# Kernel start-up: order of the first image load, the identity load and the zero fills

A Trainium2 kernel in raw Bass, reviewed for correctness before it was run.

## The reference

~~~python
import numpy as np
import jax
import jax.numpy as jnp
def _softmax(x, axis=-1):
    return jax.nn.softmax(x, axis=axis)
def _gelu(x):
    return jax.nn.gelu(x, approximate=True)
def _silu(x):
    return jax.nn.silu(x)
def _sigmoid(x):
    return jax.nn.sigmoid(x)
def _layernorm(x, axis=-1, eps=1e-05):
    m = jnp.mean(x, axis=axis, keepdims=True)
    v = jnp.var(x, axis=axis, keepdims=True)
    return (x - m) / jnp.sqrt(v + eps)
def _scatter_add(tgt, idx, src, axis=0):
    return tgt.at[idx].add(src)
def _segment_sum(src, seg, n):
    return jax.ops.segment_sum(src, seg, n)
kernel_name = 'mk_metaformer_d2_conv_nhwc256_r4_5b2418'
def setup_inputs(seed: int=0):
    np.random.seed(seed)
    _w = jnp.asarray
    def _rec_inputs():
        import jax
        import jax.numpy as jnp
        _gk = jax.random.key(seed)
        x = -0.0002023 + 1 * jax.random.normal(jax.random.fold_in(_gk, 1), (8, 56, 56, 64), jnp.float32)
        return x
    x = _rec_inputs()
    def _L0_conv_setup():
        import jax, jax.numpy as jnp
        import numpy as np
        GAMMA = 2.0
        EPS = 1e-12
        key = jax.random.key(seed)
        k1, k2 = jax.random.split(key)
        B, H, W_, C = (8, 56, 56, 64)
        x = jax.random.normal(k1, (B, H, W_, C), dtype=jnp.float32)
        W = jax.random.normal(k2, (C, C), dtype=jnp.float32) * 0.05
        return {'x': x, 'W': W}
    _L0_conv_all = _L0_conv_setup()
    _L0_conv_in = {k: v for k, v in _L0_conv_all.items() if k in ('W',)}
    del _L0_conv_all
    def _L0_ffn_setup():
        import jax, jax.numpy as jnp
        import numpy as np
        D_MODEL = 64
        N_EXPERTS = 16
        HIDDEN = 128
        SCALE = 0.02
        key = jax.random.key(seed)
        ks = jax.random.split(key, 5)
        x = jax.random.normal(ks[0], (4, 2048, D_MODEL), dtype=jnp.float32)
        gate_w = jax.random.normal(ks[1], (D_MODEL, N_EXPERTS), dtype=jnp.float32) * SCALE
        gate_b = jnp.zeros((N_EXPERTS,), dtype=jnp.float32)
        w1 = jax.random.normal(ks[2], (N_EXPERTS, D_MODEL, HIDDEN), dtype=jnp.float32) * SCALE
        w2 = jax.random.normal(ks[3], (N_EXPERTS, D_MODEL, HIDDEN), dtype=jnp.float32) * SCALE
        w3 = jax.random.normal(ks[4], (N_EXPERTS, HIDDEN, D_MODEL), dtype=jnp.float32) * SCALE
        return {'x': x, 'gate_w': gate_w, 'gate_b': gate_b, 'w1': w1, 'w2': w2, 'w3': w3}
    _L0_ffn_all = _L0_ffn_setup()
    _L0_ffn_in = {k: v for k, v in _L0_ffn_all.items() if k in ('gate_w', 'gate_b', 'w1', 'w2', 'w3')}
    del _L0_ffn_all
    def _L1_conv_setup():
        import jax, jax.numpy as jnp
        import numpy as np
        from jax import lax
        K_SIZE = 3
        STRIDE = 1
        PADDING = 1
        def _dcnv2(x, offset_w, offset_b, dcn_weight):
            k, stride, padding = (K_SIZE, STRIDE, PADDING)
            N, H, W, C = x.shape
            kk = k * k
            om = lax.conv_general_dilated(x, offset_w, window_strides=(stride, stride), padding='SAME', dimension_numbers=('NHWC', 'HWIO', 'NHWC')) + offset_b
            offset = om[..., :2 * kk]
            mask = jax.nn.sigmoid(om[..., 2 * kk:])
            oH = (H + 2 * padding - (k - 1)) // stride
            oW = (W + 2 * padding - (k - 1)) // stride
            pad_x = jnp.pad(x, ((0, 0), (padding, padding + 1), (padding, padding + 1), (0, 0)))
            base_y = jnp.arange(oH, dtype=x.dtype) * stride + padding
            base_x = jnp.arange(oW, dtype=x.dtype) * stride + padding
            kr = jnp.arange(k, dtype=x.dtype) - (k - 1) / 2.0
            inner_y = jnp.repeat(kr, k)
            inner_x = jnp.tile(kr, k)
            off_yx = offset.reshape(N, oH, oW, kk, 2)
            pos_y = base_y[None, :, None, None] + inner_y[None, None, None, :] + off_yx[..., 0]
            pos_x = base_x[None, None, :, None] + inner_x[None, None, None, :] + off_yx[..., 1]
            pos_y = jnp.clip(pos_y, 0.0, H + 2 * padding - 1.0)
            pos_x = jnp.clip(pos_x, 0.0, W + 2 * padding - 1.0)
            y1 = jnp.floor(pos_y)
            x1 = jnp.floor(pos_x)
            y1i = y1.astype(jnp.int32)
            x1i = x1.astype(jnp.int32)
            y2i = y1i + 1
            x2i = x1i + 1
            gather = jax.vmap(lambda px, yi, xi: px[yi, xi])
            v1 = gather(pad_x, y1i, x1i)
            v2 = gather(pad_x, y1i, x2i)
            v3 = gather(pad_x, y2i, x1i)
            v4 = gather(pad_x, y2i, x2i)
            lh = (pos_y - y1)[..., None]
            lw = (pos_x - x1)[..., None]
            hh = 1.0 - lh
            hw = 1.0 - lw
            value = (hh * hw * v1 + hh * lw * v2 + lh * hw * v3 + lh * lw * v4) * mask[..., None]
            value = jnp.transpose(value, (0, 1, 2, 4, 3)).reshape(N, oH, oW, C * kk)
            w = jnp.transpose(dcn_weight, (1, 2, 3, 0)).reshape(C * kk, -1)
            return jnp.einsum('nhwc,cf->nhwf', value, w)
        key = jax.random.key(seed)
        k1, k2, k3 = jax.random.split(key, 3)
        x = jax.random.normal(k1, (4, 16, 16, 64), dtype=jnp.float32)
        offset_w = jax.random.normal(k2, (3, 3, 64, 27), dtype=jnp.float32) * 0.01
        offset_b = jnp.zeros((1, 1, 1, 27), dtype=jnp.float32)
        dcn_weight = jax.random.normal(k3, (64, 64, 3, 3), dtype=jnp.float32) * 0.02
        return {'x': x, 'offset_w': offset_w, 'offset_b': offset_b, 'dcn_weight': dcn_weight}
    _L1_conv_all = _L1_conv_setup()
    _L1_conv_in = {k: v for k, v in _L1_conv_all.items() if k in ('offset_w', 'offset_b', 'dcn_weight')}
    del _L1_conv_all
    def _L1_ffn_setup():
        import jax, jax.numpy as jnp
        import numpy as np
        B, S, D = (8, 1024, 64)
        H = 4 * D
        CAPACITY = 0.5
        key = jax.random.key(seed)
        ks = jax.random.split(key, 6)
        x = jax.random.normal(ks[0], (B, S, D), dtype=jnp.float32)
        attention_mask = jnp.zeros((B, 1, 1, S), dtype=jnp.float32)
        wr = jax.random.normal(ks[1], (D, 1), dtype=jnp.float32) * 0.02
        br = jnp.zeros((1,), dtype=jnp.float32)
        w1 = jax.random.normal(ks[2], (D, H), dtype=jnp.float32) * 0.02
        b1 = jnp.zeros((H,), dtype=jnp.float32)
        w2 = jax.random.normal(ks[3], (H, D), dtype=jnp.float32) * 0.02
        b2 = jnp.zeros((D,), dtype=jnp.float32)
        return {'x': x, 'attention_mask': attention_mask, 'wr': wr, 'br': br, 'w1': w1, 'b1': b1, 'w2': w2, 'b2': b2}
    _L1_ffn_all = _L1_ffn_setup()
    _L1_ffn_in = {k: v for k, v in _L1_ffn_all.items() if k in ('attention_mask', 'wr', 'br', 'w1', 'b1', 'w2', 'b2')}
    del _L1_ffn_all
    return {'x': x, 'L0_conv_W': _L0_conv_in['W'], 'L0_ffn_gate_w': _L0_ffn_in['gate_w'], 'L0_ffn_gate_b': _L0_ffn_in['gate_b'], 'L0_ffn_w1': _L0_ffn_in['w1'], 'L0_ffn_w2': _L0_ffn_in['w2'], 'L0_ffn_w3': _L0_ffn_in['w3'], 'L1_conv_offset_w': _L1_conv_in['offset_w'], 'L1_conv_offset_b': _L1_conv_in['offset_b'], 'L1_conv_dcn_weight': _L1_conv_in['dcn_weight'], 'L1_ffn_attention_mask': _L1_ffn_in['attention_mask'], 'L1_ffn_wr': _L1_ffn_in['wr'], 'L1_ffn_br': _L1_ffn_in['br'], 'L1_ffn_w1': _L1_ffn_in['w1'], 'L1_ffn_b1': _L1_ffn_in['b1'], 'L1_ffn_w2': _L1_ffn_in['w2'], 'L1_ffn_b2': _L1_ffn_in['b2']}
def reference(x, L0_conv_W, L0_ffn_gate_w, L0_ffn_gate_b, L0_ffn_w1, L0_ffn_w2, L0_ffn_w3, L1_conv_offset_w, L1_conv_offset_b, L1_conv_dcn_weight, L1_ffn_attention_mask, L1_ffn_wr, L1_ffn_br, L1_ffn_w1, L1_ffn_b1, L1_ffn_w2, L1_ffn_b2):
    import jax
    import jax.numpy as jnp
    def _L0_conv_ref(x, W):
        import jax, jax.numpy as jnp
        import numpy as np
        GAMMA = 2.0
        EPS = 1e-12
        B, H, Wd, C = x.shape
        hw = H * Wd
        t = jnp.einsum('bhwc,cd->bhwd', x, W).reshape(B, hw, C)
        xf = x.reshape(B, hw, C)
        inv_norm = jax.lax.rsqrt(jnp.maximum(jnp.sum(xf * xf, axis=-1, keepdims=True), EPS))
        xn = xf * inv_norm
        sim = jnp.einsum('bic,bjc->bij', xn, xn)
        sim = jnp.power(jax.nn.relu(sim), GAMMA)
        y = jnp.einsum('bij,bjc->bic', sim, t)
        return y.reshape(B, H, Wd, C)
    def _L0_ffn_ref(x, gate_w, gate_b, w1, w2, w3):
        import jax, jax.numpy as jnp
        import numpy as np
        D_MODEL = 64
        N_EXPERTS = 16
        HIDDEN = 128
        SCALE = 0.02
        n_experts = w1.shape[0]
        logits = jnp.einsum('bsd,de->bse', x, gate_w) + gate_b
        probs = jax.nn.softmax(logits, axis=-1)
        top_probs, top_idx = jax.lax.top_k(probs, 2)
        top_probs = top_probs / jnp.sum(top_probs, axis=-1, keepdims=True)
        dispatch = jnp.sum(jax.nn.one_hot(top_idx, n_experts, dtype=x.dtype) * top_probs[..., None], axis=-2)
        h1 = jnp.einsum('bsd,edh->bseh', x, w1)
        h2 = jnp.einsum('bsd,edh->bseh', x, w2)
        hidden = jax.nn.silu(h1) * h2
        expert_out = jnp.einsum('bseh,eho->bseo', hidden, w3)
        return jnp.einsum('bseo,bse->bso', expert_out, dispatch)
    def _L1_conv_ref(x, offset_w, offset_b, dcn_weight):
        import jax, jax.numpy as jnp
        import numpy as np
        from jax import lax
        K_SIZE = 3
        STRIDE = 1
        PADDING = 1
        def _dcnv2(x, offset_w, offset_b, dcn_weight):
            k, stride, padding = (K_SIZE, STRIDE, PADDING)
            N, H, W, C = x.shape
            kk = k * k
            om = lax.conv_general_dilated(x, offset_w, window_strides=(stride, stride), padding='SAME', dimension_numbers=('NHWC', 'HWIO', 'NHWC')) + offset_b
            offset = om[..., :2 * kk]
            mask = jax.nn.sigmoid(om[..., 2 * kk:])
            oH = (H + 2 * padding - (k - 1)) // stride
            oW = (W + 2 * padding - (k - 1)) // stride
            pad_x = jnp.pad(x, ((0, 0), (padding, padding + 1), (padding, padding + 1), (0, 0)))
            base_y = jnp.arange(oH, dtype=x.dtype) * stride + padding
            base_x = jnp.arange(oW, dtype=x.dtype) * stride + padding
            kr = jnp.arange(k, dtype=x.dtype) - (k - 1) / 2.0
            inner_y = jnp.repeat(kr, k)
            inner_x = jnp.tile(kr, k)
            off_yx = offset.reshape(N, oH, oW, kk, 2)
            pos_y = base_y[None, :, None, None] + inner_y[None, None, None, :] + off_yx[..., 0]
            pos_x = base_x[None, None, :, None] + inner_x[None, None, None, :] + off_yx[..., 1]
            pos_y = jnp.clip(pos_y, 0.0, H + 2 * padding - 1.0)
            pos_x = jnp.clip(pos_x, 0.0, W + 2 * padding - 1.0)
            y1 = jnp.floor(pos_y)
            x1 = jnp.floor(pos_x)
            y1i = y1.astype(jnp.int32)
            x1i = x1.astype(jnp.int32)
            y2i = y1i + 1
            x2i = x1i + 1
            gather = jax.vmap(lambda px, yi, xi: px[yi, xi])
            v1 = gather(pad_x, y1i, x1i)
            v2 = gather(pad_x, y1i, x2i)
            v3 = gather(pad_x, y2i, x1i)
            v4 = gather(pad_x, y2i, x2i)
            lh = (pos_y - y1)[..., None]
            lw = (pos_x - x1)[..., None]
            hh = 1.0 - lh
            hw = 1.0 - lw
            value = (hh * hw * v1 + hh * lw * v2 + lh * hw * v3 + lh * lw * v4) * mask[..., None]
            value = jnp.transpose(value, (0, 1, 2, 4, 3)).reshape(N, oH, oW, C * kk)
            w = jnp.transpose(dcn_weight, (1, 2, 3, 0)).reshape(C * kk, -1)
            return jnp.einsum('nhwc,cf->nhwf', value, w)
        return _dcnv2(x, offset_w, offset_b, dcn_weight)
    def _L1_ffn_ref(x, attention_mask, wr, br, w1, b1, w2, b2):
        import jax, jax.numpy as jnp
        import numpy as np
        B, S, D = (8, 1024, 64)
        H = 4 * D
        CAPACITY = 0.5
        b, s, d = x.shape
        weights = (jnp.einsum('bsd,do->bso', x, wr) + br)[..., 0]
        k = max(1, int(CAPACITY * s))
        kk = k - 1 if k > 1 else 1
        _, idx = jax.lax.top_k(weights, k)
        sel_idx = idx[:, :kk]
        sel = jnp.take_along_axis(x, sel_idx[:, :, None], axis=1)
        h = jax.nn.gelu(jnp.einsum('bkd,dh->bkh', sel, w1) + b1)
        y = jnp.einsum('bkh,hd->bkd', h, w2) + b2
        w_sel = jnp.take_along_axis(weights, sel_idx, axis=1)
        y = y * w_sel[..., None]
        batch_idx = jnp.arange(b)[:, None]
        processed = jnp.zeros_like(x).at[batch_idx, sel_idx].set(y)
        return processed + x
    def _gn(v, G=32, eps=1e-05):
        B_, H_, W_, C_ = v.shape
        g = v.reshape(B_, H_, W_, G, C_ // G)
        m = jnp.mean(g, axis=(1, 2, 4), keepdims=True)
        s = jnp.var(g, axis=(1, 2, 4), keepdims=True)
        return ((g - m) / jnp.sqrt(s + eps)).reshape(v.shape)
    def _ln_c(v, eps=1e-06):
        m = jnp.mean(v, axis=-1, keepdims=True)
        s = jnp.var(v, axis=-1, keepdims=True)
        return (v - m) / jnp.sqrt(s + eps)
    def _ln_t(v, eps=1e-05):
        m = jnp.mean(v, axis=-1, keepdims=True)
        s = jnp.var(v, axis=-1, keepdims=True)
        return (v - m) / jnp.sqrt(s + eps)
    def _to_tokens(v):
        B_, H_, W_, C_ = v.shape
        return v.reshape(B_, H_ * W_, C_)
    def _from_tokens(t, like):
        return t.reshape(like.shape)
    x = x + _L0_conv_ref(_ln_c(x), L0_conv_W)
    t = _to_tokens(x)
    t = t + _L0_ffn_ref(_ln_t(t), L0_ffn_gate_w, L0_ffn_gate_b, L0_ffn_w1, L0_ffn_w2, L0_ffn_w3)
    x = _from_tokens(t, x)
    x = x + _L1_conv_ref(_ln_c(x), L1_conv_offset_w, L1_conv_offset_b, L1_conv_dcn_weight)
    t = _to_tokens(x)
    t = t + _L1_ffn_ref(_ln_t(t), L1_ffn_attention_mask, L1_ffn_wr, L1_ffn_br, L1_ffn_w1, L1_ffn_b1, L1_ffn_w2, L1_ffn_b2)
    x = _from_tokens(t, x)
    return x
_drawn_inputs = setup_inputs
def setup_inputs(seed=0):
    import zlib
    import numpy as np
    out = dict(_drawn_inputs(seed))
    spreads = {'L0_ffn_gate_b': (0.0, 0.8),
     'L1_conv_offset_b': (0.0, 0.482),
     'L1_ffn_b1': (0.0, 0.8),
     'L1_ffn_b2': (0.0, 0.8)}
    factors = {'L0_ffn_gate_w': 8.0,
     'L0_ffn_w1': 8.0,
     'L0_ffn_w2': 8.0,
     'L0_ffn_w3': 8.0,
     'L1_ffn_wr': 8.0,
     'L1_ffn_w1': 8.0,
     'L1_ffn_w2': 8.0}
    for name, (base, spread) in spreads.items():
        noise = np.random.default_rng([zlib.crc32(name.encode()), seed]).standard_normal(out[name].shape)
        drawn = base * np.exp(spread * noise) if base else spread * noise
        out[name] = jnp.asarray(drawn.astype(out[name].dtype))
    for name, factor in factors.items():
        out[name] = (out[name] * factor).astype(out[name].dtype)
    return out
~~~

## The kernel before

This version passed the check below.

Parts that the change does not touch are left out, as marked.

~~~python
from contextlib import ExitStack
import numpy as np
import concourse.bass as bass
from concourse import mybir
ACT_STEPS = (0, 3, 6)
MIX_SAMPLE, MIX_EVAC, MIX_ADD, MIX_WEIGH = (0, 2, 4, 6), (1, 3, 5), 7, (2, 3, 4, 6, 7)
MOE_SAMPLE, MOE_EVAC, MOE_ADD, MOE_WEIGH = (0, 2, 4, 6), (2, 4, 6), 7, (1, 3, 4, 5, 7)
GEO_EVAC = ((1, 3), (1, 5), (1, 7), (2, 1), (2, 3), (2, 5), (2, 7))
LAST_NORM = (8, 10, 12, 14, 18, 21)
LAST_FINAL = (20, 20, 21, 22, 22, 23, 24)
FFN_EVAC = ((11, 1), (11, 3), (11, 5), (11, 7), (12, 1), (12, 3), (12, 5))
NORM_DVE, NORM_ACT = (0, 2, 6), (0, 3, 5)
def metaformer_kernel(nc, x, conv_w, gate_w, gate_b, w1, w2, w3, off_w, off_b, dcn_w, wr, br, f1, fb1, f2, fb2,
                      ident_in, grid_in, rank_in, pick_in, tri_in, bits_in, out):
    f32, f16, i32, u32 = mybir.dt.float32, mybir.dt.float16, mybir.dt.int32, mybir.dt.uint32
    ALU, ACT, AX = mybir.AluOpType, mybir.ActivationFunctionType, mybir.AxisListType
    B, H, W, C = x.shape
    N = H * W
    TP = 128
    T = -(-N // TP)
    REM = N - (T - 1) * TP
    RP = 2 * W
    RT = N // RP
    E, HID = w1.shape[0], w1.shape[2]
    FH = f1.shape[1]
    TAPS = 9
    CT = 4
    CW = CT * RP
    NCH = RT // CT
    IWS, I0S = (384, 400), (0, 1536)
    JB = 4
    SPB = 2 * JB
    BPH = -(-T // JB)
    FULL = BPH - 1
    SPH = 2 * T
    SPI = 2 * SPH
    OC = 32
    SIDE = W + 2
    XS = 256.0
    KTOP = int(0.5 * N) - 1
    ROUNDS, NTRY = 11, 7
    LNC_EPS, LNT_EPS = 1e-6, 1e-5
    MOE1, MOE2, GATE, OFF, FFN1, ROUTE = range(6)
    NW = 6
    ACT_N = len(ACT_STEPS)
    DVE_STEPS = tuple(u for u in range(SPB) if u not in ACT_STEPS)
    DVE_N = len(DVE_STEPS)
    tables = [nc.dram_tensor(f"corner_table{q}", [SIDE * SIDE, 4 * C], f32).ap() for q in range(2)]
    rows_dram = [nc.dram_tensor(f"rows_scratch{q}", [N, C], f32).ap() for q in range(2)]
    grid_dram = nc.dram_tensor("grid_scratch", [N, 2 * TAPS], f32).ap()
    x3_dram = nc.dram_tensor("x3_scratch", [B, N, C], f32).ap()
    yw_dram = nc.dram_tensor("yw_scratch", [B - 1, N, C], f32).ap()
    ctx = ExitStack()
    with ctx:
        def sb(name, shape, dt=f32):
            return ctx.enter_context(nc.sbuf_tensor(name, shape, dt))
# ... lines 57 to 97 left out
        def routed(flat):
            return flat[0:RP, 0:RT * C].rearrange("p (t c) -> p t c", c=C)
        xin_flat, xln_flat, x1_flat, yw_flat = (sb(n, [128, RT * C]) for n in ("xin", "xln", "x1", "yw"))
        xin, xln, x1, fc = tokens_of(xin_flat), tokens_of(xln_flat), tokens_of(x1_flat), tokens_of(yw_flat)
        yw = routed(yw_flat)
        xm = sb("xm", [TP, T, C])
# ... lines 104 to 114 left out
        IWM = max(IWS)
# ... lines 116 to 134 left out
        G = sb("G", [128, 2, 4 * TAPS * C])
# ... lines 136 to 144 left out
        key, eqf, tot, run, pre = (small_flat[0:RP, i * (B - 1) * RT:(i + 1) * (B - 1) * RT] for i in range(5))
        sel = sb("sel", [RP, B, RT])
        eq16 = sb("eq16", [RP, B * RT], f16)
        cand = sb("cand", [RP, NTRY * B], i32)
        got7 = sb("got7", [RP, NTRY * B])
        kf = sb("kf", [RP, 8, B])
        ki = sb("ki", [RP, 3, B], i32)
        cnt16 = sb("cnt16", [RP, NTRY * B], f16)
        PS = [ctx.enter_context(nc.psum_tensor(f"PS{i}", [128, 2, 512], f32)) for i in range(4)]
        S = [PS[0][:, 0, :], PS[0][:, 1, :], PS[1][:, 0, :], PS[1][:, 1, :]]
        Y0, Y1, D0, D1 = PS[2][:, 0, :], PS[2][:, 1, :], PS[3][:, 0, :], PS[3][:, 1, :]
        s = {n: ctx.enter_context(nc.semaphore(n)) for n in """
            w_loaded w_staged  amax_done amax_red stage_zero table_zeroed const_done
            x_loaded x1_added
            n_centered n_squared n_var n_std n_scaled n_cast n_split n_tr n_cm
            a_centered a_squared a_var a_std a_scaled a_cast a_split a_tr a_cm
            g_centered g_squared g_var g_std g_scaled g_cast g_split g_tr g_cm
            f_centered f_squared f_var f_std f_scaled f_cast f_split f_tr f_cm
            sim_done relu_done sq_act sq_dve mixed z_ready y_done
            logits_done sm_shift sm_exp disp_split disp_tr disp_cm
            up_done silu_done hid_done share_done share_ready down_done scaled_done ytm_done x2_added
            geo_ln om_done om_ready om_tr om_taken idx_ready geo_done rows_written grid_ready
            table_written gath0 gath1 valued val_tr val_ready conv_done conv_ready dcn_done conv_added
            fup_done gelu_done fdown_done fout_read tdown_done tout_read yw_done skip_added x3_stored yw_stored
            count_in count_done tie_in tie_done x3_back0 x3_back1 yw_back0 yw_back1 bias_zero ident_loaded fin_ready out_stored0
            out_stored1""".split()}
        gath = (s["gath0"], s["gath1"])
        BODIES, GROUP = 2 * BPH, 14
        NLATE = T - FULL - 2 * NCH
        PREV, LAST = B - 2, B - 1
        ACT_H = FULL * ACT_N + 1
        DVE_H = FULL * DVE_N + 1
        V, A, P, GP = nc.vector, nc.scalar, nc.tensor, nc.gpsimd
        block = ctx.enter_context(nc.Block())
        def bc(ap, axis, n):
            v = ap.unsqueeze(axis)
            shape = list(v.shape)
            shape[axis] = n
            return v.to_broadcast(shape)
        def route_dram(t, k):
            return t[bass.ds(k, 1), :, :].rearrange("a (t p) c -> p (a t) c", p=RP)
        def whole_tiles(t):
            return t[0:(T - 1) * TP, :].rearrange("(t p) c -> p t c", p=TP)
        def last_tile(t):
            return t[(T - 1) * TP:N, :]
        def tile_rows(t):
            return TP if t < T - 1 else REM
        def tiles_of(c):
            return range(c // 2 * 7 + c % 2 * 4, T if c == NCH - 1 else (c + 1) // 2 * 7 + (c + 1) % 2 * 4)
        def start(c):
            return tiles_of(c).start * TP
        def width(c):
            return min(tiles_of(c).stop * TP, N) - start(c)
        def span(c):
            return slice(start(c), start(c) + width(c))
        def tiles(c):
            return slice(tiles_of(c).start, tiles_of(c).stop)
        def map_pieces(c):
            got, n = [], c * CW
            while n < (c + 1) * CW:
                rows = min(TP - n % TP, (c + 1) * CW - n)
                got.append((n // TP, n % TP, rows, n - c * CW))
                n += rows
            return got
        def steps(jh):
            return SPB if jh < FULL else 2
        def square_act(half_no, jh, u):
            return half_no * ACT_H + jh * ACT_N + ACT_STEPS.index(u) + 1
        def square_dve(half_no, jh, u):
            return half_no * DVE_H + jh * DVE_N + DVE_STEPS.index(u) + 1
        def y_tiles(half, m):
            return ((range(0, 6), range(6, 12)), (range(12, 19), range(19, T)))[half][m]
        def squares_taken(half_no, n):
            return 2 * half_no + n - 1
        def quarter(q):
            return slice(q * T // 4, (q + 1) * T // 4)
        def quarters_of(c):
            return [q for q in range(4) if tiles_of(c).stop <= quarter(q).stop][0] + 1
        def map_quarters(c):
            return [q for q in range(4) if map_pieces(c)[-1][0] < quarter(q).stop][0] + 1
        def late_tile(j):
            return FULL + 2 * NCH + j
        def moe_tile(c, i):
            return FULL + 2 * c + i
        def token_form(b, t):
            return b == LAST or FULL <= t < FULL + 2 * NCH
        def column_tiles(b, t):
            return b * (T - 2 * NCH) + (t + 1 if t < FULL else t + 1 - 2 * NCH)
        @block.sync
        def _(sp):
            x_flat = x.rearrange("b h w c -> b (h w) c")
            def load_x(k):
                sp.dma_start(xin[:, 0:T - 1, :], whole_tiles(x_flat[k])).then_inc(s["x_loaded"], 16)
                sp.dma_start(xin[0:REM, T - 1, :], last_tile(x_flat[k])).then_inc(s["x_loaded"], 16)
            def write_table(k):
                rows = rows_dram[k % 2]
                sp.wait_ge(s["geo_ln"], 4 * (k + 1))
                sp.dma_start(whole_tiles(rows), xln[:, 0:T - 1, :]).then_inc(s["rows_written"], 16)
                sp.dma_start(last_tile(rows), xln[0:REM, T - 1, :]).then_inc(s["rows_written"], 16)
                sp.wait_ge(s["rows_written"], 32 * (k + 1))
                tv = tables[k % 2].rearrange("(y x) (s c) -> y x s c", x=SIDE, c=C)
                for slot, (dy, dx) in enumerate(((1, 1), (1, 0), (0, 1), (0, 0))):
                    sp.dma_start(tv[dy:dy + H, dx:dx + W, slot, :], rows.rearrange("(y x) c -> y x c", x=W)).then_inc(s["table_written"], 16)
            def store_x3(f):
                sp.wait_ge(s["skip_added"], 4 * (f + 1))
                sp.dma_start(whole_tiles(x3_dram[f]), xB[f % 2][:, 0:T - 1, :]).then_inc(s["x3_stored"], 16)
                sp.dma_start(last_tile(x3_dram[f]), xB[f % 2][0:REM, T - 1, :]).then_inc(s["x3_stored"], 16)
            def store_yw(f):
                sp.wait_ge(s["yw_done"], f + 1)
                sp.dma_start(route_dram(yw_dram, f), yw).then_inc(s["yw_stored"], 16)
            sp.wait_ge(s["bias_zero"], 1)
            load_x(0)
            sp.dma_start(ident[:, :], ident_in).then_inc(s["ident_loaded"], 16)
            loads = [(ident2[0:C, :], ident_in[0:C, 0:C]), (ident2[C:128, :], ident_in[0:C, 0:C]),
                     (rank[:, :], rank_in[0:1, :].to_broadcast([TP, E])), (w_mix[:, :], conv_w),
                     (w3s[:, :, :], w3.rearrange("e h c -> h e c")),
                     (gbias[:, :], gate_b.to_broadcast([TP, E])), *[(obias[i * OC:i * OC + 27, :], off_b) for i in range(4)],
                     (dcn[:, 0:TAPS // 2, :], dcn_w[0:(TAPS - 1) * C, :].rearrange("(n k) c -> k n c", k=128)),
                     (dcn[C:128, TAPS // 2, :], dcn_w[(TAPS - 1) * C:TAPS * C, :]),
                     (brc[:, :], br.to_broadcast([RP, 1])), (fb1c[:, :], fb1.rearrange("(m p) o -> p (m o)", p=128)),
                     (f2s[:, :, :], f2.rearrange("(m k) c -> k m c", m=2)),
                     (fb2r[:, :], fb2.to_broadcast([RP, C]))]
            with nc.allow_non_contiguous_dma(reason="small constants"):
                for dst, src in loads:
                    sp.dma_start(dst, src).then_inc(s["w_loaded"], 16)
            for w, dst in ((w1, stage), (w2, stage2)):
                for h in range(2):
                    sp.dma_start(dst[h * C:(h + 1) * C, 0:E * HID].rearrange("c (e h) -> c e h", e=E),
                                 w.rearrange("e c h -> c e h")).then_inc(s["w_staged"], 16)
            with nc.allow_non_contiguous_dma(reason="small weights"):
                for h in range(2):
                    r = slice(h * C, (h + 1) * C)
                    for dst, src in ((stage3[r, 0:E], gate_w), (stage3[r, 768:769], wr), (stage3[r, 1024:1024 + FH], f1),
                                     (stage3[r, 64:64 + TAPS * OC].rearrange("c (t o) -> c t o", o=OC)[:, :, 0:27],
                                      off_w.rearrange("(t c) o -> c t o", c=C))):
                        sp.dma_start(dst, src).then_inc(s["w_staged"], 16)
            sp.dma_start(stage3[0:RP, 1280:1280 + RP], tri_in).then_inc(s["w_staged"], 16)
            sp.dma_start(stage3[0:RP, 1408:1408 + bits_in.shape[1]], bits_in).then_inc(s["w_staged"], 16)
            sp.dma_start(stage3[0:2 * E, 1536:1536 + E * C], pick_in).then_inc(s["w_staged"], 16)
            sp.wait_ge(s["stage_zero"], 1)
            parts = range(0, SIDE * SIDE * 4 * C // 128, 1682)
            for table in tables:
                tz = table.rearrange("e n -> (e n)").rearrange("(p n) -> p n", p=128)
                for a in parts:
                    sp.dma_start(tz[:, a:a + 1682], stage[:, 0:1682]).then_inc(s["table_zeroed"], 16)
            sp.wait_ge(s["table_zeroed"], 32 * len(parts))
            with nc.allow_non_contiguous_dma(reason="positions, once"):
                sp.dma_start(grid_dram.rearrange("(t p) o -> p t o", p=RP), grid_in).then_inc(s["grid_ready"], 16)
                sp.wait_ge(s["grid_ready"], 16)
                sp.dma_start(grid[:, 0:T - 1, :], whole_tiles(grid_dram)).then_inc(s["grid_ready"], 16)
                sp.dma_start(grid[0:REM, T - 1, :], last_tile(grid_dram)).then_inc(s["grid_ready"], 16)
            def image(k):
                if k >= 1:
                    write_table(k - 1)
                if k >= 2:
                    store_x3(k - 2)
                if k + 1 < B:
                    sp.wait_ge(s["x1_added"], 4 * (k + 1))
                    load_x(k + 1)
                if k >= 2:
                    store_yw(k - 2)
            for k in range(B):
                image(k)
            write_table(B - 1)
            store_x3(B - 2)
            store_yw(B - 2)
            sp.wait_ge(s["geo_done"], 2 * B)
            sp.wait_ge(s["table_written"], B * 64)
            sp.wait_ge(s["x3_stored"], 32 * (B - 1))
            sp.wait_ge(s["yw_stored"], 16 * (B - 1))
            o = out.rearrange("b h w c -> b (h w) c")
            def load_back(k):
                q = k % 2
                if k >= 2:
                    sp.wait_ge(s[f"out_stored{q}"], 16 * (k // 2))
                sp.dma_start(fin_x[q], route_dram(x3_dram, k)).then_inc(s[f"x3_back{q}"], 16)
                sp.dma_start(fin_y[q], route_dram(yw_dram, k)).then_inc(s[f"yw_back{q}"], 16)
            load_back(0)
            for k in range(B - 1):
                if k + 1 < B - 1:
                    load_back(k + 1)
                sp.wait_ge(s["fin_ready"], k + 1)
                sp.dma_start(route_dram(o, k), fin_x[k % 2]).then_inc(s[f"out_stored{k % 2}"], 16)
            q = LAST % 2
            sp.wait_ge(s["skip_added"], 4 * LAST + NCH)
            sp.dma_start(whole_tiles(x3_dram[LAST]), xB[q][:, 0:T - 1, :]).then_inc(s["x3_stored"], 16)
            sp.dma_start(last_tile(x3_dram[LAST]), xB[q][0:REM, T - 1, :]).then_inc(s["x3_stored"], 16)
            sp.wait_ge(s["x3_stored"], 32 * B)
            sp.wait_ge(s[f"out_stored{q}"], 16 * (LAST // 2))
            sp.dma_start(fin_x[q], route_dram(x3_dram, LAST)).then_inc(s[f"x3_back{q}"], 16)
            sp.wait_ge(s["fin_ready"], B)
            sp.dma_start(route_dram(o, LAST), fin_x[q]).then_inc(s[f"out_stored{q}"], 16)
            for q in range(2):
                sp.wait_ge(s[f"out_stored{q}"], 16 * ((B + 1 - q) // 2))
        @block.gpsimd
        def _(pool):
            pool.wait_ge(s["amax_done"], 1)
            GP.partition_all_reduce(amax_all[:, :], amax[:, :], 128, bass.bass_isa.ReduceOp.max).then_inc(s["amax_red"], 1)
            for b in range(B):
                pool.wait_ge(s["table_written"], (b + 1) * 64)
                for t in range(T):
                    if t in (0, GROUP):
                        pool.wait_ge(s["idx_ready"], 2 * b + 1 + t // GROUP)
                    n, rows = b * T + t, tile_rows(t)
                    if n >= 2:
                        pool.wait_ge(s["valued"], n - 1)
                    for tap in range(TAPS):
                        col = t * TAPS + tap
                        GP.indirect_dma_start(G[0:rows, n % 2, tap * 4 * C:(tap + 1) * 4 * C], None, tables[b % 2],
                                              bass.IndirectOffsetOnAxis(ap=index[0:rows, col:col + 1], axis=0)).then_inc(gath[n % 2], 16)
        @block.vector
        def _(dve):
            red = lambda o, i, op=ALU.add: V.tensor_reduce(o, i, AX.X, op)
            def scales(a, b):
                V.tensor_scalar(amax_all[:, a:b], amax_all[:, a:b], 1e-30, None, ALU.max)
                dve.drain()
                V.tensor_scalar(descale[:, a:b].bitcast(i32), amax_all[:, a:b].bitcast(i32), 0x7F800000, None, ALU.bitwise_and)
                dve.drain()
                V.tensor_scalar(wscale[:, a:b].bitcast(i32), descale[:, a:b].bitcast(i32), -1.0, float(262 << 23), ALU.mult, ALU.add)
                dve.drain()
                V.tensor_scalar(descale[:, a:b], descale[:, a:b], 1.0 / (256.0 * XS), None, ALU.mult)
                dve.drain()
            def magnitudes(tensors):
                for col, src in tensors:
# ... lines 369 to 448 left out
            def norm_piece(k, n):
# ... lines 450 to 457 left out
                for q in range(4):
                    if n == q:
                        red(st[:, 2, 0, quarter(q)], xin[:, quarter(q), :])
                    if n == 4 + q:
                        ln_center("n", xm, xin, 2, q)
                    if n == 11 + q:
                        ln_square_sum("n", k, tmp, 2, q)
# ... lines 465 to 621 left out
            def mixer(k):
                for half in range(2):
# ... lines 624 to 648 left out
                    for m in range(2):
                        dve.wait_ge(s["y_done"], k * 4 + half * 2 + m + 1)
                        ts = y_tiles(half, m)
                        r = slice(ts.start, ts.stop)
                        V.tensor_tensor(x1[:, r, :], xin[:, r, :], (D1, Y1)[m][0:TP, 0:len(ts) * C].rearrange("p (t c) -> p t c", c=C),
                                        ALU.add).then_inc(s["x1_added"], 1)
            def gate(k):
# ... lines 656 to 682 left out
                tt(p, p, bc(r, 2, E), ALU.mult)
                first_max(o1, m1, p)
                V.scalar_tensor_tensor(p, o1, -2.0, p, ALU.mult, ALU.add)
                dve.drain()
                first_max(o2, m2, p)
                tt(den, m1, m2, ALU.add)
                V.reciprocal(r, den)
                dve.drain()
                V.scalar_tensor_tensor(m1, m1, XS, r, ALU.mult, ALU.mult)
                V.scalar_tensor_tensor(m2, m2, XS, r, ALU.mult, ALU.mult)
                dve.drain()
                V.tensor_tensor(o1, o1, bc(m1, 2, E), ALU.mult)
                V.tensor_tensor(o2, o2, bc(m2, 2, E), ALU.mult)
                dve.drain()
                tt(disp[:, :, :], o1, o2, ALU.add)
                V.tensor_copy(dsplit[:, :, 0:E], disp[:, :, :])
                dve.drain()
                V.tensor_tensor(dsplit[:, :, E:2 * E], disp[:, :, :], dsplit[:, :, 0:E], ALU.subtract).then_inc(s["disp_split"], 1)
            def experts_chunk(k, c):
                n0 = k * (NCH * E) + c * E
                p0 = k * (NCH * E // 2) + c * (E // 2)
                w = width(c)
                def scale_pair(p):
                    dve.wait_ge(s["share_ready"], p0 + p + 1)
                    dve.wait_ge(s["down_done"], p0 + p + 1)
                    V.tensor_tensor(scaled_y[:, p % 2, 0:w], Y0[:, 0:w], share[:, p % 2, 0:w], ALU.mult).then_inc(s["scaled_done"], 1)
                for e in range(E):
                    dve.wait_ge(s["silu_done"], n0 + e + 1)
                    V.scalar_tensor_tensor(hid[:, e % 4, 0:w], S[2 + e % 2][:, 0:w], descale[:, MOE2:MOE2 + 1], silu[:, e % 2, 0:w],
                                           ALU.mult, ALU.mult).then_inc(s["hid_done"], 1)
                    if k >= 1 and e % 8 == MOE_ADD:
                        sample_add(k - 1, moe_tile(c, e // 8))
                    if e % 2 and e > 1:
                        scale_pair(e // 2 - 1)
                    for piece in range(5):
                        if k >= 1 and e % 8 == MOE_WEIGH[piece]:
                            weigh(k - 1, moe_tile(c, e // 8) + 1, piece)
                    if k >= 2 and c == 0 and e == 8:
                        ffn_weigh(k - 2)
                    for m in range(3):
                        if k + 1 < B and e % 8 == NORM_DVE[m]:
                            norm_piece(k + 1, 6 * c + 3 * (e // 8) + m)
                scale_pair(E // 2 - 1)
                dve.wait_ge(s["ytm_done"], k * NCH + c + 1)
                y = D1[0:TP, :].rearrange("p (t h c) -> p t h c", t=CT, h=2)
                r, n = tiles(c), len(tiles_of(c))
                V.tensor_tensor(x1[:, r, :], x1[:, r, :], y[:, 0:n, 0, :], ALU.add)
                dve.drain()
                if k >= 2 and c == 0:
                    dve.wait_ge(s["x3_stored"], 32 * (k - 1))
                V.tensor_tensor(xB[k % 2][:, r, :], x1[:, r, :], y[:, 0:n, 1, :], ALU.add).then_inc(s["x2_added"], 1)
            def ffn_bias(f):
                dve.wait_ge(s["fdown_done"], f + 1)
                w = w_all[:, f, :]
                V.tensor_scalar(w, D1[0:RP, 448:448 + RT], descale[0:RP, ROUTE:ROUTE + 1], brc[:, 0:1], ALU.mult, ALU.add)
                for i, bank in enumerate((Y0, Y1, D0, D1)):
                    t0, t1 = i * 2 * CT, min((i + 1) * 2 * CT, RT)
                    ins = V.tensor_tensor(yw[:, t0:t1, :], bank[0:RP, 0:(t1 - t0) * C].rearrange("p (t c) -> p t c", c=C),
                                          bc(fb2r[:, :], 1, t1 - t0), ALU.add)
                ins.then_inc(s["fout_read"], 1)
            def ffn_weigh(f):
                dve.drain()
                w = w_all[:, f, :]
                V.tensor_tensor(yw[:, :, :], yw[:, :, :], bc(w, 2, C), ALU.mult).then_inc(s["yw_done"], 1)
            def rounds_prepare():
                V.memset(bits_f[:, :, :], 0.0)
                V.memset(incs[:, :, :], 0.0)
                dve.drain()
                V.tensor_copy(bits_f[:, 0, :], powers[:, 0:1].to_broadcast([RP, NTRY]))
                V.tensor_copy(incs[:, 0, 0:1], powers[:, 0:1])
                for o in range(2):
                    low = powers[:, 7 + 2 * o:48:9]
                    V.tensor_copy(incs[:, 1 + o::2, :], bc(low, 2, NTRY))
                    for v in range(NTRY):
                        V.tensor_scalar(bits_f[:, 1 + o::2, v], low, float(v + 1), None, ALU.mult)
                dve.drain()
                V.tensor_copy(bits[:, :, :], bits_f[:, :, :])
                dve.drain()
            def image(k):
                mixer(k)
                dve.drain()
                ln_sum(x1[:, :, :], 0)
                ln_mean(0)
                for q in range(4):
                    ln_center("a", xm, x1, 0, q)
                if k >= 1:
                    weigh(k - 1, FULL, 0)
                    weigh(k - 1, FULL, 1)
                    sample_add(k - 1, FULL - 1)
                for q in range(4):
                    ln_square_sum("a", k, tmp, 0, q)
                ln_var("a", 0, LNT_EPS)
                if k >= 1:
                    weigh(k - 1, FULL, 2)
                ln_invert("a", k, 0)
                for q in range(4):
                    ln_scale("a", xm, 0, q)
                if k >= 1:
                    weigh(k - 1, FULL, 3)
                for q in range(4):
                    split_l("a", k, 0, q)
                if k >= 1:
                    weigh(k - 1, FULL, 4)
                gate(k)
                if k >= 2:
                    ffn_bias(k - 2)
                for c in range(NCH):
                    experts_chunk(k, c)
                geo_start(k)
            V.memset(table_cell[:, :], 0.0)
            V.memset(xin[:, T - 1, :], 0.0)
            V.memset(stage3[:, 0:1280], 0.0)
            V.memset(obias[:, :], 0.0).then_inc(s["bias_zero"], 1)
            V.memset(grid[:, T - 1, :], 0.0)
            V.memset(om[:, :, :], 0.0)
            dve.wait_ge(s["ident_loaded"], 16)
            V.tensor_copy(ident16[:, :], ident[:, :])
            for n in range(6 * NCH):
                norm_piece(0, n)
            V.memset(padded[:, :], 0.0)
            V.memset(zero16[:, :], 0.0)
            V.memset(ones16[:, :], 1.0)
            V.memset(pick[:, :], 0.0)
            V.memset(dcn[0:C, TAPS // 2, :], 0.0)
            dve.wait_ge(s["w_staged"], 16 * 15)
            dve.wait_ge(s["w_loaded"], 16 * 16)
            weights = ((MOE1, w1h[:, :], w1l[:, :], stage[:, 0:E * HID]), (MOE2, w2h[:, :], w2l[:, :], stage2[:, 0:E * HID]),
                       (GATE, gateh[:, :], gatel[:, :], stage3[:, 0:E]), (OFF, offh[:, :], offl[:, :], stage3[:, 64:64 + TAPS * OC]),
                       (FFN1, f1h[:, :], f1l[:, :], stage3[:, 1024:1024 + FH]), (ROUTE, wrh[:, 0:1], wrl[:, 0:1], stage3[:, 768:769]))
            magnitudes([(col, src) for col, _h, _l, src in weights])
            V.tensor_copy(tri16[:, :], stage3[0:RP, 1280:1280 + RP])
            V.tensor_copy(powers[:, :], stage3[0:RP, 1408:1408 + 48])
            V.tensor_copy(pick[0:2 * E, :], stage3[0:2 * E, 1536:1536 + E * C])
            dve.drain()
            V.memset(cnt16[:, :], 0.0).then_inc(s["amax_done"], 1)
            dve.wait_ge(s["amax_red"], 1)
            scales(0, NW)
            for col, h, l, src in weights:
                V.tensor_scalar(h, src, wscale[:, col:col + 1], None, ALU.mult)
            dve.drain()
            for col, h, l, src in weights:
                V.scalar_tensor_tensor(l, src, wscale[:, col:col + 1], h, ALU.mult, ALU.subtract)
            dve.drain()
            V.memset(cnt16[:, :], 0.0).then_inc(s["const_done"], 1)
            V.memset(stage[:, :], 0.0).then_inc(s["stage_zero"], 1)
            rounds_prepare()
            for k in range(B):
                image(k)
            for j in range(BPH + 2):
                for u in range(SPB):
                    geo_prepare(LAST, j, u)
                    if j < NLATE and u == MIX_ADD:
                        sample_add(PREV, late_tile(j))
                    for piece in range(5):
                        if j < NLATE - 1 and MIX_WEIGH[piece] == u:
                            weigh(PREV, late_tile(j) + 1, piece)
            def views(b0, nb):
                f = lambda v: v[:, 0:nb * RT].rearrange("p (b t) -> p b t", b=nb)
                img = slice(b0, b0 + nb)
                return f, w_all[:, img, :], [kf[:, i, img] for i in range(8)], [ki[:, i, img] for i in range(3)], S[0][0:RP, :]
            def choose_start(b0, nb, n):
                f, w, (sgn, kth, got, *_r), (now, *_i), ps = views(b0, nb)
                V.tensor_scalar(f(hit), w, 0.0, None, ALU.is_ge)
                V.memset(now, 0.0)
                dve.drain()
                tokens(cnt16[:, 0:nb], f(hit))
                dve.wait_ge(s["count_done"], n + 1)
                V.tensor_scalar(got, ps[:, 0:nb], float(KTOP), None, ALU.is_ge)
                dve.drain()
                V.tensor_scalar(sgn, got, 2.0, -1.0, ALU.mult, ALU.add)
                V.tensor_scalar(kth, got, float(KTOP - (N - KTOP + 1)), float(N - KTOP + 1), ALU.mult, ALU.add)
                dve.drain()
                V.tensor_tensor(f(key), w, bc(sgn, 2, RT), ALU.mult)
            def tokens(dst, src):
                with nc.allow_low_precision("counts up to RT are exact in float16"):
                    red(dst, src).then_inc(s["count_in"], 1)
            def round_try(b0, nb, i):
                f, _w, _kf, (now, *_i), _ps = views(b0, nb)
                c7 = cand[:, 0:NTRY * nb].rearrange("p (b c) -> p b c", b=nb)
                dve.drain()
                V.tensor_tensor(c7, bc(now, 2, NTRY), bits[:, bass.ds(i, 1), :].to_broadcast([RP, nb, NTRY]), ALU.bitwise_or)
                dve.drain()
                h7 = hit[:, 0:NTRY * nb * RT].rearrange("p (b c t) -> p b c t", b=nb, c=NTRY)
                V.tensor_tensor(h7, bc(f(key), 2, NTRY), bc(c7.bitcast(f32), 3, RT), ALU.is_ge)
                dve.drain()
                tokens(cnt16[:, 0:NTRY * nb], hit[:, 0:NTRY * nb * RT].rearrange("p (c t) -> p c t", t=RT))
            def round_take(b0, nb, i, n):
                _f, _w, (_sgn, kth, *_r), (now, add, *_i), ps = views(b0, nb)
                g7 = got7[:, 0:NTRY * nb].rearrange("p (b c) -> p b c", b=nb)
                dve.wait_ge(s["count_done"], n + i + 2)
                V.tensor_tensor(g7, ps[:, 0:NTRY * nb].rearrange("p (b c) -> p b c", b=nb), bc(kth, 2, NTRY), ALU.is_ge)
                dve.drain()
                V.tensor_tensor(g7, g7, incs[:, bass.ds(i, 1), :].to_broadcast([RP, nb, NTRY]), ALU.mult)
                dve.drain()
                with nc.allow_low_precision("three bits of an integer are exact"):
                    red(add, g7)
                dve.drain()
                V.tensor_tensor(now, now, add, ALU.bitwise_or)
            def choose_end(b0, nb, n):
                f, w, (sgn, _k, _g, thr, need, *_r), (now, *_i), ps = views(b0, nb)
                chosen = sel[:, b0:b0 + nb, :]
                dve.drain()
                V.tensor_tensor(thr, now.bitcast(f32), sgn, ALU.mult)
                dve.drain()
                V.tensor_tensor(chosen, w, bc(thr, 2, RT), ALU.is_gt)
                V.tensor_tensor(f(eqf), w, bc(thr, 2, RT), ALU.is_equal)
                dve.drain()
                V.tensor_copy(eq16[:, 0:nb * RT], eqf[:, 0:nb * RT])
                tokens(cnt16[:, 0:nb], chosen)
                dve.wait_ge(s["count_done"], n + ROUNDS + 2)
                V.tensor_scalar(need, ps[:, 0:nb], -1.0, float(KTOP), ALU.mult, ALU.add).then_inc(s["tie_in"], 1)
                dve.wait_ge(s["tie_done"], 1 if n == 0 else 2)
                V.tensor_copy(pre[:, 0:nb * RT], S[0][0:RP, 0:nb * RT])
                V.tensor_copy(tot[:, 0:nb * RT], S[1][0:RP, 0:nb * RT])
                dve.drain()
                a, o = f(tot), f(run)
                V.memset(o[:, :, 0:1], 0.0)
                V.tensor_copy(o[:, :, 1:RT], a[:, :, 0:RT - 1])
                dve.drain()
                a, o = o, a
                for sh in (1, 2, 4, 8, 16):
# ... lines 904 to 1016 left out
        def _(act):
# ... lines 1018 to 1054 left out
            def offsets_tm(i, g):
# ... lines 1056 to 1059 left out
                def taken(o, func):
                    even, odd = ps[:, 0:4:2, :, o], ps[:, 1:2 * n_odd:2, :, o]
                    at = lambda first, n, count: om[:, GROUP * g + first:GROUP * g + first + 7 * (n - 1) + count, o]
                    for i in range(2):
                        A.activation(at(7 * i, 1, 3), even[:, i, 0:3, :], func)
                        A.activation(at(7 * i + 3, 1, 1)[0:REM], even[0:REM, i, 3:4, :], func)
                    for i in range(n_odd):
                        A.activation(at(7 * i + 3, 1, 1)[REM:TP], odd[REM:TP, i, 0:1, :], func)
                        ins = A.activation(at(7 * i + 4, 1, 3), odd[:, i, 1:4, :], func)
                    return ins
# ... lines 1070 to 1257 left out
        def _(pe):
# ... lines 1259 to 1316 left out
            def offsets(i, g, taps):
# ... lines 1318 to 1322 left out
                for tap in taps:
                    for w in (offh, offl):
                        for m in range(nt):
                            y, at = 8 * (4 * g + m) + tap // 3, m % 2 * REM
                            ins = mm(D1[m * OC:(m + 1) * OC, at:at + CW].rearrange("p (y x) -> p y x", x=W), w[:, tap * OC:(tap + 1) * OC],
                                     pad_v[:, y:y + 8, tap % 3:tap % 3 + W], tap == 0 and w is offh, tap == TAPS - 1 and w is offl)
# ... lines 1329 to 1609 left out
def kernel(**inputs):
# ... lines 1611 to 1615 left out
    B, H, W, C = a["x"].shape
    T, TP, E = H // 2, 2 * W, a["L0_ffn_w1"].shape[0]
# ... lines 1618 to 1627 left out
    arrays = {
# ... lines 1629 to 1635 left out
        "rank_in": _np.tile(_np.arange(E, 0, -1, dtype=_np.float32), (TP, 1)), "pick_in": pick.reshape(2 * E, E * C),
        "tri_in": _np.triu(_np.ones((TP, TP), _np.float32), 1),
        "bits_in": _np.tile(_np.concatenate([tries.ravel(), adds.ravel()]).astype(_np.float32), (TP, 1)),
    }
    nc = _bacc.Bacc("TRN2", target_bir_lowering=False, num_devices=1)
    args = {n: nc.dram_tensor(n, v.shape, _mybir.dt.from_np(v.dtype), kind="ExternalInput").ap() for n, v in arrays.items()}
    out = nc.dram_tensor("out", (B, H, W, C), _mybir.dt.float32, kind="ExternalOutput").ap()
# ... lines 1643 to 1646 left out
~~~

## The change

The change lets the first image and the identity matrix start loading at once, so the sync queue no longer waits for the Vector engine's zero fills first. The fill of the last token tile of `xin` is narrowed to rows `REM:TP`, the rows the image load never writes, so the fill and the load can run together. The wait on `bias_zero` moves below these two loads and still guards the constant and staged weight loads, which land in buffers the Vector engine clears.

~~~diff
--- before.py
+++ after.py
@@ -251,11 +251,11 @@
                 sp.dma_start(last_tile(x3_dram[f]), xB[f % 2][0:REM, T - 1, :]).then_inc(s["x3_stored"], 16)
             def store_yw(f):
                 sp.wait_ge(s["yw_done"], f + 1)
                 sp.dma_start(route_dram(yw_dram, f), yw).then_inc(s["yw_stored"], 16)
-            sp.wait_ge(s["bias_zero"], 1)
             load_x(0)
             sp.dma_start(ident[:, :], ident_in).then_inc(s["ident_loaded"], 16)
+            sp.wait_ge(s["bias_zero"], 1)
             loads = [(ident2[0:C, :], ident_in[0:C, 0:C]), (ident2[C:128, :], ident_in[0:C, 0:C]),
                      (rank[:, :], rank_in[0:1, :].to_broadcast([TP, E])), (w_mix[:, :], conv_w),
                      (w3s[:, :, :], w3.rearrange("e h c -> h e c")),
                      (gbias[:, :], gate_b.to_broadcast([TP, E])), *[(obias[i * OC:i * OC + 27, :], off_b) for i in range(4)],
@@ -789,9 +789,9 @@
                 for c in range(NCH):
                     experts_chunk(k, c)
                 geo_start(k)
             V.memset(table_cell[:, :], 0.0)
-            V.memset(xin[:, T - 1, :], 0.0)
+            V.memset(xin[REM:TP, T - 1, :], 0.0)
             V.memset(stage3[:, 0:1280], 0.0)
             V.memset(obias[:, :], 0.0).then_inc(s["bias_zero"], 1)
             V.memset(grid[:, T - 1, :], 0.0)
             V.memset(om[:, :, :], 0.0)
~~~

## The check

The check is the build for the chip, then a run in the instruction-level simulator with its race detector on. The run must end, and the outputs must be finite and agree with the reference within bounds. The ways it can end:

A. it passes
B. a data race: two accesses to the same memory (SBUF, PSUM or DRAM) that nothing orders, a PSUM bank conflict among them
C. a semaphore race: a wait that different increments can meet, or an increment or clear that is not ordered with a wait and can change what the wait sees
D. deadlock or hang: instructions wait on each other for ever, whether the build finds the cycle, the simulator stops, or the run times out
E. NaN or inf turns up in an output or on the way
F. wrong values: finite, but they differ from the reference by more than the check allows
G. a read of memory that was never written or still holds another tile's data, or an access out of bounds
H. the build refuses the kernel: no space, an operand or instruction that the hardware rules do not allow, or a check of the builder such as low-precision accumulation
I. the chip stops the program with an error

## The review, before the run

Sizes: N = 3136, TP = 128, T = 25, REM = 64. The last tile of `xin` holds tokens on partitions 0–63, and partitions 64–127 are padding.

**Fill against load.** `load_x(0)` writes `xin[:, 0:T - 1, :]` (tiles 0–23) and `xin[0:REM, T - 1, :]` (partitions 0–63 of tile 24). The new fill `V.memset(xin[REM:TP, T - 1, :], 0.0)` writes partitions 64–127 of tile 24. No byte is shared. The accepted code already does the same with `dcn`: a memset on `[0:C]` runs beside a DMA into `[C:128]`. Start partition 64 with 64 rows is an ordinary operand. Safe.

**Other buffers behind `bias_zero`.** `stage3` and `obias` are cleared before the increment. Their DMAs are still issued after `sp.wait_ge(s["bias_zero"], 1)`. Safe.

`ident` has no visible zero fill, and its readers need only `ident_loaded`. Safe. `table_cell` is read in hidden code. It would suffer only if its reader had relied on `x_loaded` or `ident_loaded` alone.

**Counts and progress.** `bias_zero` reaches 1 and SP still waits for 1. `x_loaded` still gets 32 per image and `ident_loaded` 16. The DVE wait on `ident_loaded` now depends on nothing from DVE, so no cycle appears. The later `load_x` calls do not rewrite the padding rows, so they stay zero in every image's norm.

**Fill against its reader.** This is the place to distrust. `norm_piece(0, 3)` runs `red(st[:, 2, 0, quarter(3)], xin[:, quarter(3), :])`. `quarter(3)` is 18:25, so it reads tile 24 on all 128 partitions, including the rows just filled.

Before the change there was a full chain: fill, `bias_zero` (on the later `obias` memset), SP wait, DMA, then `x_loaded` and `ident_loaded` back to DVE. DVE's wait on `ident_loaded` therefore proved that the fill had finished.

After the change both DMAs are issued before SP waits. Neither `ident_loaded` nor `x_loaded` says anything about the fill. What remains between the fill and the reduce is four memsets, the waits on `ident_loaded` and `x_loaded`, the `ident16` copy and three reduces, all in DVE program order.

Program order is not enough. The Trainium skill's page "VectorE: DVE Perf Modes" states that the flush between Vector ops does not make a same-engine read-after-write safe. It also reports that one intervening op removed the stale read on silicon, so real data would probably be right here. A detector that works from ordering would still want a drain or a semaphore.

The kernel is written that way even over distance. `V.tensor_scalar(h, src, ...)` runs for six tensors, then `dve.drain()`, then the reads of `h`. `ffn_weigh` drains before reading what `ffn_bias` wrote long before.

No drain is visible between the fill and piece 3. The open question is the hidden head of `norm_piece`. In steady state pieces 0–3 need only `x_loaded`, because `xin` comes from DMA, so a drain there would have had no purpose. In `image`, the drain before `ln_sum(x1[:, :, :], 0)` stands at the call site, which suggests that the summing steps carry none of their own. The first natural drain is around the mean at piece 4, one piece too late. A drain at the head of every piece would make this version safe.

**Later reads of the padding.** `ln_center` starts at piece 4, after the mean, and should be covered by drains. The mixer's `x1` add comes much later.

**Numerics.** The values are the same as before: zero rows in the padding and the same image. If the simulator executes Vector ops in order, no NaN reaches the reduce. A failure would be reported as an ordering fault.

Chances: A 40, B 52, C 1, D 1, E 1, F 1, G 3, H 1, I 0.

Forecast: B.

## The result

The version failed with a data race.

~~~text
RaceCondition: Single-core race (core 0)
READ(xin) without proper synchronization with prior op WRITE(xin) which is DVE instruction #2, but this READ is only synchronized with DVE instructions through #0.
Prior Instruction I-5897 : DVE Memset out=[dt.float32@xin_set+116224:[[1792, 64], [1, 64]]] mode=Const constant=0 
Current Instruction I-5908 : DVE TensorReduce out=[dt.float32@st_set+418:[[600, 128], [1, 7]]] in=[dt.float32@xin_set+1152:[[1792, 128], [64, 7], [1, 64]]] op=AluOpType.add axis=AxisListType.X 
~~~

## The repair

A later version passed the same check. Against the failing version:

~~~diff
--- before.py
+++ after.py
@@ -785,18 +785,19 @@
                     weigh(k - 1, FULL, 4)
                 gate(k)
                 if k >= 2:
                     ffn_bias(k - 2)
                 for c in range(NCH):
                     experts_chunk(k, c)
                 geo_start(k)
             V.memset(table_cell[:, :], 0.0)
             V.memset(xin[REM:TP, T - 1, :], 0.0)
+            dve.drain()
             V.memset(stage3[:, 0:1280], 0.0)
             V.memset(obias[:, :], 0.0).then_inc(s["bias_zero"], 1)
             V.memset(grid[:, T - 1, :], 0.0)
             V.memset(om[:, :, :], 0.0)
             dve.wait_ge(s["ident_loaded"], 16)
             V.tensor_copy(ident16[:, :], ident[:, :])
             for n in range(6 * NCH):
                 norm_piece(0, n)
             V.memset(padded[:, :], 0.0)
~~~

## Why

The racing bytes can be read off the tool message. The row stride 1792 is `RT * C` = 28 × 64. The write's offset 116224 equals 64 × 1792 + 24 × 64, so it starts at partition 64, tile 24, and covers 64 rows by 64 columns. That is `V.memset(xin[REM:TP, T - 1, :], 0.0)`.

The read's offset 1152 is 18 × 64, with 7 tiles on 128 partitions. That is `quarter(3)` = 18:25 in `red(st[:, 2, 0, quarter(q)], xin[:, quarter(q), :])`, reached at n = 3 of `norm_piece(0, n)`. The other quarters reach no further than tile 17, so the reduces for n = 0, 1 and 2 do not touch tile 24.

Both instructions run on the Vector engine, and the detector does not take program order on that engine as an ordering. In the passing version the order came by way of the sync queue. The fill preceded the `obias` memset, which carries `.then_inc(s["bias_zero"], 1)`. The sync queue waited for that before `load_x(0)` and the `ident` load. The Vector engine then ran `dve.wait_ge(s["ident_loaded"], 16)`, and that wait handed back the knowledge that the fill was complete.

The change moves `sp.wait_ge(s["bias_zero"], 1)` below those loads. They are now issued with no Vector work behind them, so neither `ident_loaded` nor `x_loaded` carries any. The tool says so: the prior write is "DVE instruction #2", while the read is "only synchronized with DVE instructions through #0". If the count starts at one, #1 is the `table_cell` memset, #2 is this fill, and #0 means no Vector instruction at all.

The fault therefore needs two things: the moved wait, and the lack of any other completion order between the fill and the reduce. Narrowing the fill to `REM:TP` is not the cause. It keeps the fill clear of the bytes the load writes, and both the moved wait and the narrowed fill stay in the repaired version, which passes.

The repair adds one line, `dve.drain()`, directly after the fill. The drain waits until the engine is idle, so every later Vector instruction, this reduce included, comes after the fill's completion. This is real ordering, not a silenced check. It also keeps the aim of the change, since the first loads still do not wait for the fills. No other line differs. Putting the wait back above `load_x(0)` would also order the pair, as the earlier passing version did, but would give up the overlap.

The body of `norm_piece` is partly left out. That no drain stands on the path before its fourth reduce follows from the tool's "through #0", not from lines that can be read. The run stopped at its first report, but the repaired version passes with nothing else changed.

## On a chip

Harm on the chip looks unlikely here: the Trainium skill's "VectorE: DVE Perf Modes" measures stale same-engine reads between consecutive Vector ops, but one intervening op removed them, and here four memsets, a copy and three reduces intervene. By that page's model of held instructions, the `stage3` memset, whose output starts in another quadrant than the fill's, would itself wait for the fill to finish. This rests on that page and the code; no chip run is shown.

## The review in hindsight

The review was right, and the deciding step was to ask what the old wait had proved besides keeping the load off the fill: "DVE's wait on `ident_loaded` therefore proved that the fill had finished." It then worked out that `quarter(3)` reads tile 24 on all 128 partitions and named `norm_piece(0, 3)`, which is the read in the tool message. From the `dve.drain()` lines elsewhere it took it that this kernel does not rely on program order within the Vector engine. It left open whether `norm_piece` drains at its head, and the code for that is left out.

One small gap: for the silicon it cited only the intervening op. The same page's rule on start quadrants, applied to a fill at partition 64 followed by a memset at partition 0, gives a second reason why the data would probably be right there.

## What to carry to other kernels

When a semaphore wait is moved or removed, list everything it ordered, including pairs on the engine that raised the semaphore: a round trip through another queue may be the only thing that orders that engine's own write before its own later read. Making the write and the DMA disjoint settles only that pair; look next for whoever reads the written rows. Several instructions between a write and a read on the Vector engine did not satisfy the race detector here, while a drain between the two did.
